# A change to a kernel

A Trainium2 kernel in raw Bass. Each change is traced through the code before it is run; then its result is given, and at the end why.

## The inputs

From the reference program:

~~~python
kernel_name = 'mk_gnn_resnorm_d1_gnn_r32_fa42e3'
_drawn_inputs = setup_inputs
def setup_inputs(seed: int=0):
    np.random.seed(seed)
    _w = jnp.asarray
    def _rec_inputs():
        import jax
        import jax.numpy as jnp
        _gk = jax.random.key(seed)
        x = -0.000202 + 1 * jax.random.normal(jax.random.fold_in(_gk, 1), (3125, 64), jnp.float32)
        _s = jax.random.randint(jax.random.fold_in(_gk, 2), (50000,), 0, 3125, jnp.int32)
        _d = jax.random.randint(jax.random.fold_in(_gk, 3), (50000,), 0, 3125, jnp.int32)
        _loop = jnp.arange(3125, dtype=jnp.int32)
        src = jnp.concatenate([_s, _d, _loop])
        dst = jnp.concatenate([_d, _s, _loop])
        _o = jnp.argsort(dst, stable=True)
        src = src[_o]
        dst = dst[_o]
        edge_type_16 = jax.random.randint(jax.random.fold_in(_gk, 12), (103125,), 0, 16, jnp.int32)
        return (x, src, dst, edge_type_16)
    x, src, dst, edge_type_16 = _rec_inputs()
    def _L0_gnn_setup():
        import jax, jax.numpy as jnp
        import numpy as np
        N_NODES = 3125
        N_EDGES = 31250
        D_IN = 64
        D_OUT = 64
        N_RELS = 16
        key = jax.random.key(seed)
        k1, k2, k3, k4, k5 = jax.random.split(key, 5)
        feat = jax.random.normal(k1, (N_NODES, D_IN), dtype=jnp.float32)
        weight = jax.random.normal(k2, (N_RELS, D_IN, D_OUT), dtype=jnp.float32) * 0.05
        src = jax.random.randint(k3, (N_EDGES,), 0, N_NODES)
        dst = jax.random.randint(k4, (N_EDGES,), 0, N_NODES)
        etypes = jax.random.randint(k5, (N_EDGES,), 0, N_RELS)
        return {'feat': feat, 'weight': weight, 'src': src, 'dst': dst, 'etypes': etypes}
    _L0_gnn_all = _L0_gnn_setup()
    _L0_gnn_in = {k: v for k, v in _L0_gnn_all.items() if k in ('weight',)}
    del _L0_gnn_all
    return {'x': x, 'src': src, 'dst': dst, 'edge_type_16': edge_type_16, 'L0_gnn_weight': _L0_gnn_in['weight']}
def setup_inputs(seed=0):
    import zlib
    import numpy as np
    out = dict(_drawn_inputs(seed))
    spreads = {}
    factors = {}
    for name, (base, spread) in spreads.items():
        noise = np.random.default_rng([zlib.crc32(name.encode()), seed]).standard_normal(out[name].shape)
        drawn = base * np.exp(spread * noise) if base else spread * noise
        out[name] = jnp.asarray(drawn.astype(out[name].dtype))
    for name, factor in factors.items():
        out[name] = (out[name] * factor).astype(out[name].dtype)
    return out
~~~

## The kernel

This version passes the check below. Parts that the changes do not touch are left out, as marked.

~~~python
import concourse.bass as bass
from concourse import mybir
from contextlib import ExitStack
def gnn_resnorm(nc, x, src, dst, etype, weight, out):
    f32, i32, f16, bf16 = mybir.dt.float32, mybir.dt.int32, mybir.dt.float16, mybir.dt.bfloat16
    ALU, ACT, AX = mybir.AluOpType, mybir.ActivationFunctionType, mybir.AxisListType
    PE_ENG, DVE_ENG = mybir.EngineType.PE, mybir.EngineType.DVE
    N, D = x.shape
    R = weight.shape[0]
    E = src.shape[0]
    P = 128
    GT = 13
    OWN = (3, 3)
    LATE = GT - 3
    assert max(OWN) <= 3
    HALF = (0, 7, GT)
    TILES = -(-E // P)
    G = TILES // GT
    assert G * GT == TILES and G % 2 == 0
    LAST = G // 2 - 1
    ROW = GT * P
    REAL = E - (G - 1) * ROW
    PAD = ROW - REAL
    WIN = 7
    KEYS = WIN * R
    SPAN = 512 // R
    FAR = float(1 << 20)
    EPS = 1e-5
    NP = 125
    NB = N // NP
    assert NP * NB == N
    MID = N // 2
    OUTW = N + SPAN
    PW = 16
    SPLIT = 3
    RP = SPLIT + 1
    CUT = 3
    CUTW = [-(-n * P // (2 * CUT)) * 2 for n in OWN]
    OWNW = [CUT * w for w in CUTW]
    GAP = 2
    APICK = 5
    VPICK = NB - APICK
    XHALF = (0, 13, NB)
    XB = 4
    XT = -(-NB // XB)
    YCUT = (0, 8, 16, 21, NB)
    YT = len(YCUT) - 1
    YB = 8
    NQ = 112
    GQ = 48
    PARTS = ((0, NQ), (NQ, NP))
    RQ = R // 2
    x_parts = nc.dram_tensor("x_parts", [N, RP * D], bf16, kind="Internal").ap()
    ctx = ExitStack()
    with ctx:
        def sb(name, shape, dt=f32):
            return ctx.enter_context(nc.sbuf_tensor(name, shape, dt))
        def sem(name):
            return ctx.enter_context(nc.semaphore(name))
        def sem2(name):
            return [sem(f"{name}{u}") for u in range(2)]
        src_i = sb("src_i", [G, ROW], i32)
# ... lines 63 to 84 left out
        ident = sb("ident", [P, P])
# ... lines 86 to 88 left out
        w_pair = sb("w_pair", [2 * D, RQ, D])
# ... lines 90 to 93 left out
        rows = sb("rows", [P, 2, GT, RP * D], bf16)
# ... lines 95 to 97 left out
        pick_all = [sb(f"pick{u}", [P, NB * OWNW[u]], bf16) for u in range(2)]
        pick = [pick_all[u][0:NP, :].rearrange("p (b e) -> p b e", b=NB) for u in range(2)]
        away = sb("away", [NP, APICK, max(OWNW)], bf16)
        node_neg = sb("node_neg", [NP, NB])
        one = sb("one", [NP, 1])
        aggT = sb("aggT", [2 * D, 2, 2 * SPAN, RQ])
        y, sq = x_sb, x_rest
        w_mean = sb("w_mean", [2 * D, RQ])
        x_mean = sb("x_mean", [NP, NB])
        sqsum = sb("sqsum", [NP, NB])
        var = sb("var", [NP, NB])
        std = sb("std", [NP, NB])
        rstd = sb("rstd", [NP, NB])
# ... lines 111 to 122 left out
        agg = [ctx.enter_context(nc.psum_tensor(f"agg{u}", [P, 2, 512], f32)) for u in range(2)]
        rel = ctx.enter_context(nc.psum_tensor("rel", [P, 512], f32))
        own = [ctx.enter_context(nc.psum_tensor(f"own{h}", [P, 512], f32)) for h in range(3)]
# ... lines 126 to 135 left out
        xT_done, xT_taken = sem("xT_done"), sem("xT_taken")
        gidx_ready, rows_in, late_in = sem2("gidx_ready"), sem2("rows_in"), sem2("late_in")
        src_b_in, src_h_ready, pick_ready = sem2("src_b_in"), sem2("src_h_ready"), sem2("pick_ready")
        away_ready, act_pick_ready = sem("away_ready"), sem2("act_pick_ready")
        own_done, own_rows = sem2("own_done"), sem2("own_rows")
        onehot_ready, agg_ready, agg_copied = sem2("onehot_ready"), sem2("agg_ready"), sem2("agg_copied")
        rel_ready, rel_added = sem2("rel_ready"), sem("rel_added")
        out_zeroed, w_centered, x_centered = sem("out_zeroed"), sem("w_centered"), sem("x_centered")
        table_loaded = sem("table_loaded")
        y_done, sq_done, sqsum_done = sem("y_done"), sem("sq_done"), sem("sqsum_done")
        var_done, std_done, rstd_done = sem("var_done"), sem("std_done"), sem("rstd_done")
        y_ready, out_done = sem("y_ready"), sem("out_done")
        g_prep, g_setT, g_set, g_w_in = sem("g_prep"), sem("g_setT"), sem("g_set"), sem("g_w_in")
# ... lines 149 to 154 left out
        def tile_view(t):
            return t[:, :].rearrange("g (j e) -> g j e", e=P)
        def group_loop(eng, body, first=0, last=LAST + 1):
            if first == 0:
                body(0)
                first = 1
            with eng.Fori(first, last) as i:
                body(i)
        def y_bank(n):
            bank = (own[0], own[1], own[2], rel)[n]
            k = YCUT[n + 1] - YCUT[n]
            return bank[0:NP, 0:k * D].rearrange("p (b d) -> p b d", d=D)
        def is_first(i):
            return isinstance(i, int) and i == 0
        def go_general(eng):
            eng.wait_ge(any_set, 1)
            v = nc.values_load_multi_w_load_instructions(any_far[0:1, 0:1], engines=[eng.engine], min_val=0, max_val=int(FAR),
                                                         skip_runtime_bounds_check_because="zero or FAR")[1][0]
            return eng.If(v > 0)
        @block.sync
        def _(sp):
            def load(tile, a, s, pad_src):
                for g0, g1 in ((0, GQ), (GQ, G - 1)):
                    sp.dma_start(tile[g0:g1, :], a[g0 * ROW:g1 * ROW].rearrange("(g e) -> g e", e=ROW)).then_inc(s, 16)
                sp.dma_start(tile[G - 1:G, 0:REAL], a[(G - 1) * ROW:E].rearrange("(o e) -> o e", o=1)).then_inc(s, 16)
                sp.dma_start(tile[G - 1:G, REAL:ROW], pad_src).then_inc(s, 16)
            def row(a):
                return a[E - PAD:E].rearrange("(o e) -> o e", o=1)
            def spread_sources(i, u):
                if not is_first(i):
                    sp.wait_ge(src_h_ready[u], i)
                a = src[bass.ds(i * (2 * ROW) + u * ROW, OWNW[u])]
                sp.dma_start(src_b[u][:, :], a.rearrange("(o e) -> o e", o=1).to_broadcast([P, OWNW[u]])).then_inc(src_b_in[u], 16)
# ... lines 188 to 202 left out
            def turn(i):
                spread_sources(i, 0)
                spread_sources(i, 1)
# ... lines 206 to 220 left out
        def _(pool):
            pool.memset(far_i[:, :], -int(FAR)).then_inc(far_set, 1)
            pool.memset(ident[:, :], 0.0).then_inc(ident_zero, 1)
            pool.iota(ramp[:, :, 0:R], pattern=[[R, WIN], [1, R]], base=0, channel_multiplier=0,
                      allow_small_or_imprecise_dtypes=True).then_inc(const_set, 1)
            pool.wait_ge(ident_zero, 1)
            pool.affine_select(out=ident[:, :], in_=ident[:, :], compare_op=ALU.not_equal, fill=1.0,
# ... lines 228 to 230 left out
            pool.iota(node_neg[:, :], pattern=[[-1, NB]], base=MID, channel_multiplier=-NB,
                      allow_small_or_imprecise_dtypes=True).then_inc(const_set, 1)
            pool.memset(one[:, :], 1.0).then_inc(const_set, 1)
            pool.memset(zeros[:, :], 0.0).then_inc(zeros_set, 1)
            pool.memset(outT[:, :], 0.0).then_inc(out_zeroed, 1)
            pool.wait_ge(x_in[0], 32)
            pool.tensor_copy(xp[:, 0:XHALF[1], RP - 1, :], x_sb[:, 0:XHALF[1], :]).then_inc(again_done[0], 1)
            pool.wait_ge(parts_out, 64)
            def fetch(i, u):
                if not is_first(i):
                    pool.wait_ge(agg_ready[u], i)
                pool.wait_ge(gidx_ready[u], i + 1)
                pool.nop(nofuse=True)
                for j in range(OWN[u], GT):
                    pool.indirect_dma_start(
                        rows[:, u, j, :], None, x_parts,
                        bass.IndirectOffsetOnAxis(ap=gidx[:, u, j:j + 1], axis=0)).then_inc(rows_in[u] if j < LATE else late_in[u], 16)
            def turn(i):
                fetch(i, 0)
                fetch(i, 1)
            group_loop(pool, turn)
            with go_general(pool):
                pool.iota(g_ramp[:, :, :], pattern=[[1, NB], [NB, NP]], base=0, channel_multiplier=0,
                          allow_small_or_imprecise_dtypes=True).then_inc(g_set, 1)
                with pool.Fori(0, TILES) as t:
                    pool.wait_ge(g_idx_ready, t + 1)
# ... lines 257 to 260 left out
        def _(act):
# ... lines 262 to 265 left out
            for n in range(2):
                b0, b1 = XHALF[n], XHALF[n + 1]
                act.wait_ge(x_in[n], 32)
                act.activation(xp[:, b0:b1, 0, :], x_sb[:, b0:b1, :], ACT.Copy).then_inc(high_done, 1)
            for n in range(2):
                b0, b1 = XHALF[n], XHALF[n + 1]
                act.wait_ge(rest_done, n + 1)
                act.activation(xp[:, b0:b1, 1, :], x_rest[:, b0:b1, :], ACT.Copy).then_inc(middle_done, 1)
            act.activation(xp[:, XHALF[1]:NB, RP - 1, :], x_sb[:, XHALF[1]:NB, :], ACT.Copy).then_inc(again_done[1], 1)
            act.wait_ge(srcT_done, 1)
            iv = idx[:, :].rearrange("p (g j) -> p j g", j=GT)
            for n, (j0, j1) in enumerate(((0, 8), (8, GT))):
                act.activation(iv[:, j0:j1, :], own[n][:, 0:(j1 - j0) * G].rearrange("p (j g) -> p j g", g=G), ACT.Copy).then_inc(idx_done, 1)
            act.wait_ge(idx_done, 2)
            def group_indices(i, u):
                if not is_first(i):
                    act.wait_ge(late_in[u], i * (16 * (GT - LATE)))
                act.activation(gidx[:, u, :], idx[:, bass.ds(i * (2 * GT) + u * GT, GT)], ACT.Copy).then_inc(gidx_ready[u], 1)
            def narrow_sources(i, u):
                act.wait_ge(src_b_in[u], (i + 1) * 16)
                if not is_first(i):
                    act.wait_ge(pick_ready[u], i * VPICK)
                    act.wait_ge(act_pick_ready[u], i)
                act.activation(src_h[u][:, :, 0:CUTW[u]], src_b[u][0:NP, :].rearrange("p (c w) -> p c w", c=CUT), ACT.Copy, bias=-float(MID)).then_inc(src_h_ready[u], 1)
            def clear_agg(u):
                act.activation(agg[u][:, :, :], zeros[:, :].rearrange("p (h k) -> p h k", h=2), ACT.Copy).then_inc(agg_copied[u], 1)
            def take_agg(i, u):
                act.wait_ge(agg_ready[u], i + 1)
                if not is_first(i):
                    act.wait_ge(rel_ready[u], i)
                for q in range(2):
                    act.activation(aggT[q * D:(q + 1) * D, u, :, :],
                                   agg[u][q * D:(q + 1) * D, :, :].rearrange("d h (n r two) -> d (h n) r two", r=RQ, two=2)[:, :, :, q],
                                   ACT.Copy).then_inc(agg_copied[u], 1)
                act.wait_ge(agg_copied[u], i * 3 + 3)
                clear_agg(u)
            def act_picks(i, u, part):
                if part == 0:
                    if not is_first(i):
                        act.wait_ge(own_done[u], i * OWN[u])
                        act.wait_ge(act_pick_ready[u], i)
                        act.wait_ge(act_pick_ready[1 - u], i + u)
                    elif u == 1:
                        act.wait_ge(act_pick_ready[0], 1)
                    act.wait_ge(src_h_ready[u], i + 1)
                cuts = (0, APICK // 2, APICK)
                b0, b1 = cuts[part % 2], cuts[part % 2 + 1]
                if part < 2:
                    for b in range(b0, b1):
                        last = act.activation(away[:, b, 0:OWNW[u]].rearrange("p (c w) -> p c w", c=CUT), src_h[u][:, :, 0:CUTW[u]], ACT.Abs,
                                              bias=node_neg[:, VPICK + b:VPICK + b + 1])
                    last.then_inc(away_ready, 1)
                else:
                    act.wait_ge(away_ready, i * 4 + (2 * u + part - 1))
                    for b in range(b0, b1):
                        last = act.activation(pick[u][:, VPICK + b, :], away[:, b, 0:OWNW[u]], ACT.Relu, bias=one[:, :], scale=-1.0)
                    if part == 3:
                        last.then_inc(act_pick_ready[u], 1)
            def take_own(i, u, between=lambda h: None):
                for h in range(OWN[u]):
                    act.wait_ge(own_done[u], i * OWN[u] + (h + 1))
                    act.activation(rows[:, u, h, 0:SPLIT * D], own[h % 3][:, 0:SPLIT * D], ACT.Copy).then_inc(own_rows[u], 1)
                    act.activation(rows[:, u, h, SPLIT * D:RP * D], own[h % 3][:, 0:D], ACT.Copy).then_inc(own_rows[u], 1)
                    between(h)
            group_indices(0, 0)
            group_indices(0, 1)
            act.wait_ge(et_in, 64)
            act.activation(et_f[:, :], et_i[:, :], ACT.Copy).then_inc(et_cast, 1)
            narrow_sources(0, 0)
            act.wait_ge(const_set, 5)
# ... lines 336 to 339 left out
            for n, (j0, j1) in enumerate(((0, 8), (8, GT))):
                act.activation(kv[:, j0:j1, :], agg[1][:, n, 0:(j1 - j0) * G].rearrange("p (j g) -> p j g", g=G), ACT.Copy).then_inc(krel_done, 1)
            act_picks(0, 0, 3)
            narrow_sources(0, 1)
            act.wait_ge(zeros_set, 1)
            clear_agg(0)
            act_picks(0, 1, 0)
            act_picks(0, 1, 1)
            take_own(0, 0)
            act_picks(0, 1, 2)
            act_picks(0, 1, 3)
            act.wait_ge(krel_done, 2)
            clear_agg(1)
            def turn(i, more=True):
                if more:
                    narrow_sources(i + 1, 0)
                    group_indices(i + 1, 0)
                take_agg(i, 0)
                take_own(i, 1, lambda h: act_picks(i + 1, 0, h) if more else None)
                if more:
                    act_picks(i + 1, 0, 3)
                if more:
                    narrow_sources(i + 1, 1)
                    group_indices(i + 1, 1)
                take_agg(i, 1)
                if more:
                    take_own(i + 1, 0, lambda h: act_picks(i + 1, 1, h))
                    act_picks(i + 1, 1, 3)
            group_loop(act, turn, last=LAST)
            turn(LAST, more=False)
            with go_general(act):
                with act.Fori(0, TILES) as t:
                    act.wait_ge(g_step, t + 1)
                    act.activation(g_idx[:, :], idx[:, bass.ds(t, 1)], ACT.Copy).then_inc(g_idx_ready, 1)
                    act.wait_ge(g_T_done, t + 1)
                    act.activation(g_rowsT[:, :], rel[0:D, 0:P], ACT.Copy).then_inc(g_T_taken, 1)
            act.activation(std[:, 0:1], one[:, :], ACT.Sqrt).then_inc(table_loaded, 1)
            act.wait_ge(table_loaded, 1)
# ... lines 378 to 387 left out
        def _(dve):
            v = nc.vector
            def picks(i, u):
                dve.wait_ge(src_h_ready[u], i + 1)
                if not is_first(i):
                    dve.wait_ge(own_done[u], i * OWN[u])
                for b in range(VPICK):
                    v.tensor_scalar(pick[u][:, b, :], src_h[u][:, :, 0:CUTW[u]], node[:, b:b + 1], None, ALU.is_equal).then_inc(pick_ready[u], 1)
            steps = [0]
            def step(ins):
                steps[0] += 1
                ins.then_inc(prep, 1)
            def settle():
                dve.wait_ge(prep, steps[0])
# ... lines 402 to 423 left out
            settle()
            v.tensor_scalar(par[:, 0:GT], start[:, :], float(R), None, ALU.mult).then_inc(par_set, 1)
            v.tensor_copy(par[:, GT:GT + 2], base[:, :]).then_inc(par_set, 1)
            for h in range(2):
# ... lines 428 to 433 left out
            settle()
            v.tensor_reduce(par[:, GT + 2:PW], far[:, :], AX.X, ALU.max).then_inc(par_set, 1)
            step(v.scalar_tensor_tensor(shift[:, :], wstart[:, :], float(R), far[:, :], ALU.mult, ALU.add))
            settle()
# ... lines 438 to 445 left out
            dve.wait_ge(krel_done, 2)
            def onehots(i, u):
                if not is_first(i):
                    dve.wait_ge(agg_ready[u], i)
                for j in range(GT):
                    last = v.tensor_scalar(onehot[:, u, j, :], ramp[:, :, 0:R],
                                           krel[:, bass.ds(i * (2 * GT) + (u * GT + j), 1)], None, ALU.is_equal)
                last.then_inc(onehot_ready[u], 1)
            def half_starts(i, u):
                return nc.values_load_multi_w_load_instructions(
                    par_row[0:1, bass.ds(i * (2 * PW) + (u * PW + GT), 2)], engines=[DVE_ENG], min_val=0, max_val=N - 1,
                    skip_runtime_bounds_check_because="a node index of the edge list")[1]
            def add_rel(i, u, at):
                if is_first(i) and u == 0:
                    dve.wait_ge(out_zeroed, 1)
                dve.wait_ge(rel_ready[u], i + 1)
                for h in range(2):
                    if not (is_first(i) and u == 0 and h == 0):
                        dve.wait_ge(rel_added, i * 4 + (2 * u + h))
                    o = outT[:, bass.ds(at[h], SPAN)]
                    v.tensor_tensor(o, o, rel[0:D, h * SPAN:(h + 1) * SPAN], ALU.add).then_inc(rel_added, 1)
            onehots(0, 0)
            picks(0, 1)
            def take_mean(t, mean, done, n):
                v.tensor_reduce(mean[:, :], t[:, :, :], AX.X, ALU.add).then_inc(done, 1)
                dve.wait_ge(done, 1)
                v.scalar_tensor_tensor(t[:, :, :], mean[:, :].rearrange("p (b o) -> p b o", o=1).to_broadcast([t.shape[0], n, D]),
                                       -1.0 / D, t[:, :, :], ALU.mult, ALU.add).then_inc(done, 1)
            dve.wait_ge(w_in, 32)
            take_mean(w_pair, w_mean, w_centered, RQ)
            dve.wait_ge(par_in, 16)
            def add_x():
                ov = outT[:, 0:N].rearrange("d (p b) -> d b p", b=NB)
                dve.wait_ge(rel_added, 4 * LAST + 2)
                for n in range(XT):
                    b0, k = n * XB, min(XB, NB - n * XB)
                    dve.wait_ge(xT_done, n + 1)
                    o = ov[:, b0:b0 + k, :]
                    v.tensor_tensor(o, o, own[n % 3][0:D, 0:k * NP].rearrange("d (b p) -> d b p", p=NP), ALU.add).then_inc(xT_taken, 1)
                dve.wait_ge(xT_taken, XT)
            def turn(i, more=True):
                at = [half_starts(i, u) for u in range(2)]
                if not more:
                    dve.wait_ge(again_done[0], 1)
                    dve.wait_ge(again_done[1], 1)
                    take_mean(x_sb, x_mean, x_centered, NB)
                onehots(i, 1)
                if more:
                    picks(i + 1, 0)
                add_rel(i, 0, at[0])
                if not more:
                    add_x()
                if more:
                    onehots(i + 1, 0)
                    picks(i + 1, 1)
                add_rel(i, 1, at[1])
            group_loop(dve, turn, last=LAST)
            v.tensor_reduce(any_far[:, :], par_row[:, :].rearrange("o (g w) -> o g w", w=PW)[:, :, PW - 1:PW].rearrange("o g w -> o (g w)"),
                            AX.X, ALU.max).then_inc(any_set, 1)
            turn(LAST, more=False)
            def finish(n):
                b0, b1 = YCUT[n], YCUT[n + 1]
                dve.wait_ge(std_done, n + 1)
                v.reciprocal(rstd[:, b0:b1], std[:, b0:b1]).then_inc(rstd_done, 1)
                dve.wait_ge(rstd_done, n + 1)
                v.tensor_tensor(y[:, b0:b1, :], y_bank(n),
                                rstd[:, b0:b1].rearrange("p (b o) -> p b o", o=1).to_broadcast([NP, b1 - b0, D]),
                                ALU.mult).then_inc(y_ready, 1)
            with go_general(dve):
                dve.wait_ge(g_w_in, 16)
                g_mean = sqsum[0:D, 0:R]
                v.tensor_reduce(g_mean, g_w[:, :, :], AX.X, ALU.add).then_inc(g_w_centered, 1)
                dve.wait_ge(g_w_centered, 1)
                v.scalar_tensor_tensor(g_w[:, :, :], g_mean.rearrange("p (b o) -> p b o", o=1).to_broadcast([D, R, D]),
                                       -1.0 / D, g_w[:, :, :], ALU.mult, ALU.add).then_inc(g_w_centered, 1)
                v.tensor_scalar(shift[:, :], far[:, :], -FAR, None, ALU.add).then_inc(g_prep, 1)
                dve.wait_ge(g_prep, 1)
                v.tensor_tensor(tile_view(g_dst_f), tile_view(dst_f),
                                shift[:, :].rearrange("g (j o) -> g j o", o=1).to_broadcast([G, GT, P]), ALU.add).then_inc(g_prep, 1)
                for n, a in enumerate((g_dst, g_et)):
                    av = a[:, :].rearrange("p (g j) -> p j g", j=GT)
                    dve.wait_ge(g_setT, n + 1)
                    for m, (j0, j1) in enumerate(((0, 8), (8, GT))):
                        v.tensor_copy(av[:, j0:j1, :], own[m][:, 0:(j1 - j0) * G].rearrange("p (j g) -> p j g", g=G)).then_inc(g_set, 1)
                dve.wait_ge(own_done[1], (LAST + 1) * OWN[1])
                dve.wait_ge(g_set, 5)
                v.memset(g_msg[:, :], 0.0).then_inc(g_step, 1)
                with dve.Fori(0, TILES) as t:
                    dve.wait_ge(g_step, t + 1)
                    v.tensor_scalar(g_rel[:, :], ramp[:, 0, 0:R], g_et[:, bass.ds(t, 1)], None, ALU.is_equal).then_inc(g_msg_ready, 1)
                    v.tensor_scalar(g_hot[:, :, :], g_ramp[:, :, :], g_dst[:, bass.ds(t, 1)], None, ALU.is_equal).then_inc(g_msg_ready, 1)
                    dve.wait_ge(g_msg_ready, t * 5 + 1)
                    dve.wait_ge(g_all_done, t + 1)
# ... lines 539 to 543 left out
                    dve.wait_ge(g_msg_ready, t * 5 + 4)
                    v.tensor_reduce(g_msg[:, :], g_all[:, :, :].rearrange("p r d -> p d r"), AX.X, ALU.add).then_inc(g_msg_ready, 1)
                dve.wait_ge(g_added, 1)
                yv = y[:, :, :].rearrange("p b d -> p (b d)")
# ... lines 548 to 550 left out
                ov = outT[:, 0:N].rearrange("d (p b) -> d b p", b=NB)
                dve.wait_ge(rel_added, 2 * G)
                for n in range(XT):
                    b0, k = n * XB, min(XB, NB - n * XB)
                    dve.wait_ge(g_sumT, n + 1)
                    o = ov[:, b0:b0 + k, :]
                    v.tensor_tensor(o, o, own[n % 3][0:D, 0:k * NP].rearrange("d (b p) -> d b p", p=NP), ALU.add).then_inc(g_final, 1)
            for n in range(YT):
                b0, b1 = YCUT[n], YCUT[n + 1]
                dve.wait_ge(sq_done, n + 1)
                v.tensor_reduce(sqsum[:, b0:b1], sq[:, b0:b1, :], AX.X, ALU.add).then_inc(sqsum_done, 1)
                dve.wait_ge(sqsum_done, n + 1)
                v.tensor_scalar(var[:, b0:b1], sqsum[:, b0:b1], 1.0 / D, EPS, ALU.mult, ALU.add).then_inc(var_done, 1)
                if n >= 1:
                    finish(n - 1)
            finish(YT - 1)
        @block.tensor
        def _(pe):
            def edge_transposes(a, banks, done):
                for j in range(GT):
                    last = nc.tensor.transpose(banks[j // 8][:, (j % 8) * G:(j % 8 + 1) * G],
                                               a[:, j * P:(j + 1) * P], ident[0:G, 0:G])
                last.then_inc(done, 1)
            pe.wait_ge(const_set, 5)
            pe.wait_ge(src_cast, 1)
            edge_transposes(src_f, own[0:2], srcT_done)
            def fetch_own(i, u):
                if not is_first(i):
                    pe.wait_ge(pick_ready[u], (i + 1) * VPICK)
                    pe.wait_ge(act_pick_ready[u], i + 1)
                if u == 1:
                    pe.wait_ge(own_rows[0], (i + 1) * (2 * OWN[0]))
                elif not is_first(i):
                    pe.wait_ge(own_rows[1], i * (2 * OWN[1]))
                def product(h, b):
                    return nc.tensor.matmul(own[h][:, 0:SPLIT * D], pick[u][:, b, h * P:(h + 1) * P],
                                            xp[:, b, 0:SPLIT, :].rearrange("p s d -> p (s d)"), start=(b == 0), stop=(b == NB - 1))
                if is_first(i):
                    for b in range(NB):
                        if b < VPICK:
                            pe.wait_ge(pick_ready[u], b + 1)
                        elif b == VPICK:
                            pe.wait_ge(act_pick_ready[u], 1)
                        for h in range(OWN[u]):
                            last = product(h, b)
                            if b == NB - 1:
                                last.then_inc(own_done[u], 1)
                else:
                    for h in range(OWN[u]):
                        for b in range(NB):
                            last = product(h, b)
                        last.then_inc(own_done[u], 1)
            def window_starts(i, u):
                return nc.values_load_multi_w_load_instructions(
                    par_row[0:1, bass.ds(i * (2 * PW) + u * PW, GT)], engines=[PE_ENG], min_val=0, max_val=(SPAN - WIN) * R,
                    skip_runtime_bounds_check_because="clamped when it was worked out")[1]
            def aggregate(i, u, at):
                pe.wait_ge(agg_copied[u], i * 3 + 1)
                pe.wait_ge(onehot_ready[u], i + 1)
                pe.wait_ge(own_rows[u], (i + 1) * (2 * OWN[u]))
                for j in range(GT):
                    if j == OWN[u]:
                        pe.wait_ge(rows_in[u], (i + 1) * (16 * (LATE - OWN[u])))
                    if j == LATE:
                        pe.wait_ge(late_in[u], (i + 1) * (16 * (GT - LATE)))
                    for s in range(SPLIT):
                        last = nc.tensor.matmul(
                            agg[u][:, int(j >= HALF[1]), bass.ds(at[j], KEYS)],
                            rows[:, u, j, s * D:(s + 2) * D], onehot[:, u, j, :],
                            start=(j in HALF and s == 0), stop=(j + 1 in HALF and s == SPLIT - 1), skip_group_check=True)
                last.then_inc(agg_ready[u], 1)
            def relate(i, u):
                pe.wait_ge(agg_copied[u], i * 3 + 3)
                if not (is_first(i) and u == 0):
                    pe.wait_ge(rel_added, i * 4 + 2 * u)
                for q in range(RQ):
                    last = nc.tensor.matmul(rel[0:D, 0:2 * SPAN], w_pair[:, q, :], aggT[:, u, :, q],
                                            start=(q == 0), stop=(q == RQ - 1))
                last.then_inc(rel_ready[u], 1)
            pe.wait_ge(idx_done, 2)
            pe.wait_ge(krel_cast, 1)
            edge_transposes(krel_f, (agg[1][:, 0, :], agg[1][:, 1, :]), krelT_done)
            fetch_own(0, 0)
            pe.wait_ge(par_in, 16)
            aggregate(0, 0, window_starts(0, 0))
            def transpose_x(n0, n1):
                pe.wait_ge(x_centered, 2)
                pe.wait_ge(own_rows[1], (LAST + 1) * (2 * OWN[1]))
                for n in range(n0, n1):
                    if n >= 3:
                        pe.wait_ge(xT_taken, n - 2)
                    for b in range(n * XB, min((n + 1) * XB, NB)):
                        c = (b - n * XB) * NP
                        last = nc.tensor.transpose(own[n % 3][0:D, c:c + NP], x_sb[:, b, :], ident[0:NP, 0:NP])
                    last.then_inc(xT_done, 1)
            def turn(i, more=True):
                at = window_starts(i, 1)
                fetch_own(i, 1)
                if is_first(i):
                    pe.wait_ge(w_centered, 2)
                relate(i, 0)
                if not more:
                    transpose_x(0, 3)
                aggregate(i, 1, at)
                if not more:
                    transpose_x(3, XT)
                if more:
                    at = window_starts(i + 1, 0)
                    fetch_own(i + 1, 0)
                relate(i, 1)
                if more:
                    aggregate(i + 1, 0, at)
            group_loop(pe, turn, last=LAST)
            turn(LAST, more=False)
            with go_general(pe):
                pe.wait_ge(g_prep, 2)
                pe.wait_ge(xT_taken, XT)
                pe.wait_ge(agg_copied[0], (LAST + 1) * 3 + 1)
                pe.wait_ge(agg_copied[1], (LAST + 1) * 3 + 1)
                edge_transposes(g_dst_f, own[0:2], g_setT)
                pe.wait_ge(g_set, 3)
# ... lines 672 to 676 left out
                with pe.Fori(0, TILES) as t:
                    pe.wait_ge(g_rows_in, (t + 1) * 16)
                    pe.nop(nofuse=True)
                    nc.tensor.transpose(rel[0:D, 0:P], g_rows[:, :], ident[:, :]).then_inc(g_T_done, 1)
                    pe.wait_ge(g_T_taken, t + 1)
                    pe.nop(nofuse=True)
# ... lines 683 to 690 left out
                    last.then_inc(g_step, 1)
                nc.tensor.matmul(rel[0:D, 0:D], zeros[:, 0:D], zeros[:, 0:D], start=True, stop=True).then_inc(g_added, 1)
                for n in range(XT):
                    pe.wait_ge(g_sum, -(-min((n + 1) * XB, NB) // YB))
# ... lines 695 to 700 left out
                pe.wait_ge(g_final, XT)
            pe.wait_ge(rel_added, 2 * G)
            pe.wait_ge(xT_taken, XT)
            yv = outT[:, 0:N].rearrange("d (p b) -> d b p", b=NB)
# ... lines 705 to 708 left out
def kernel(x, src, dst, edge_type_16, L0_gnn_weight):
    import numpy as np
    import concourse.bacc as bacc
    from concourse import mybir as mb
    from concourse.bass_utils import run_bass_kernel_spmd
    nc = bacc.Bacc("TRN2", target_bir_lowering=False, num_devices=1)
    arrays = {"x": x, "src": src, "dst": dst, "edge_type": edge_type_16, "weight": L0_gnn_weight}
    arrays = {f"in_{k}": np.ascontiguousarray(v) for k, v in arrays.items()}
    args = [nc.dram_tensor(k, v.shape, mb.dt.from_np(v.dtype), kind="ExternalInput").ap() for k, v in arrays.items()]
    out = nc.dram_tensor("out", arrays["in_x"].shape, mb.dt.float32, kind="ExternalOutput").ap()
    gnn_resnorm(nc, *args, out)
    return run_bass_kernel_spmd(nc, [arrays], core_ids=[0]).results[0]["out"]
~~~

## The check

Each version is built for the chip and then run in the instruction-level simulator with its race detector on. The run must end, and the outputs must be finite and agree with the reference within bounds. A version can fail by a data race, a semaphore race, a deadlock, NaN or inf, wrong values, a read of memory that it has not written, or a refusal by the build. The simulator fills memory that was never written with NaN and refuses most reads of bytes that still belong to an earlier tile. The race detector takes semaphore waits and drains, with what follows from them, as order. Queue order serves between TensorE's matmuls and transposes, except in the row-tile case below; on another engine it does not order a compute instruction's write after an earlier compute instruction's read, whatever the distance. It also counts as data races, when nothing orders them, two engines on one PSUM bank and 32-partition quadrant, reads included; two matmuls from different row tiles of one tiling mode into one bank and quadrant; and two Pool instructions in which different Q7 cores both read or both write the same 16 partitions, the cores being counted from each operand's start partition. A wait on an engine's compute instruction covers its earlier compute instructions. Most reads of SBUF or PSUM bytes last written under another tensor's name are refused, padding included.

## Change 1, to the kernel above

~~~diff
--- before.py
+++ after.py
@@ -10,9 +10,9 @@
     E = src.shape[0]
     P = 128
     GT = 13
-    OWN = (3, 3)
+    OWN = (4, 3)
     LATE = GT - 3
-    assert max(OWN) <= 3
+    assert OWN == (4, 3)
     HALF = (0, 7, GT)
     TILES = -(-E // P)
     G = TILES // GT
@@ -24,6 +24,7 @@
     WIN = 7
     KEYS = WIN * R
     SPAN = 512 // R
+    assert 4 * SPAN == P
     FAR = float(1 << 20)
     EPS = 1e-5
     NP = 125
@@ -101,6 +102,7 @@
         node_neg = sb("node_neg", [NP, NB])
         one = sb("one", [NP, 1])
         aggT = sb("aggT", [2 * D, 2, 2 * SPAN, RQ])
+        rel_rows = sb("rel_rows", [4 * SPAN, D])
         y, sq = x_sb, x_rest
         w_mean = sb("w_mean", [2 * D, RQ])
         x_mean = sb("x_mean", [NP, NB])
@@ -139,7 +141,7 @@
         away_ready, act_pick_ready = sem("away_ready"), sem2("act_pick_ready")
         own_done, own_rows = sem2("own_done"), sem2("own_rows")
         onehot_ready, agg_ready, agg_copied = sem2("onehot_ready"), sem2("agg_ready"), sem2("agg_copied")
-        rel_ready, rel_added = sem2("rel_ready"), sem("rel_added")
+        rel_ready, rel_taken, relT_ready, rel_added = sem("rel_ready"), sem("rel_taken"), sem("relT_ready"), sem("rel_added")
         out_zeroed, w_centered, x_centered = sem("out_zeroed"), sem("w_centered"), sem("x_centered")
         table_loaded = sem("table_loaded")
         y_done, sq_done, sqsum_done = sem("y_done"), sem("sq_done"), sem("sqsum_done")
@@ -160,6 +162,12 @@
                 first = 1
             with eng.Fori(first, last) as i:
                 body(i)
+        def own_slot(u, h):
+            bank = (own[0], own[0], own[1], own[1], own[2], own[2], rel)[u * OWN[0] + h]
+            c = (0, 256, 0, 256, 0, 256, 256)[u * OWN[0] + h]
+            return bank[:, c:c + SPLIT * D]
+        def own_pair(k):
+            return own[k][:, :].rearrange("p (h c) -> p h c", h=2)
         def y_bank(n):
             bank = (own[0], own[1], own[2], rel)[n]
             k = YCUT[n + 1] - YCUT[n]
@@ -292,7 +300,7 @@
             def take_agg(i, u):
                 act.wait_ge(agg_ready[u], i + 1)
                 if not is_first(i):
-                    act.wait_ge(rel_ready[u], i)
+                    act.wait_ge(rel_ready, i)
                 for q in range(2):
                     act.activation(aggT[q * D:(q + 1) * D, u, :, :],
                                    agg[u][q * D:(q + 1) * D, :, :].rearrange("d h (n r two) -> d (h n) r two", r=RQ, two=2)[:, :, :, q],
@@ -321,12 +329,20 @@
                         last = act.activation(pick[u][:, VPICK + b, :], away[:, b, 0:OWNW[u]], ACT.Relu, bias=one[:, :], scale=-1.0)
                     if part == 3:
                         last.then_inc(act_pick_ready[u], 1)
-            def take_own(i, u, between=lambda h: None):
-                for h in range(OWN[u]):
-                    act.wait_ge(own_done[u], i * OWN[u] + (h + 1))
-                    act.activation(rows[:, u, h, 0:SPLIT * D], own[h % 3][:, 0:SPLIT * D], ACT.Copy).then_inc(own_rows[u], 1)
-                    act.activation(rows[:, u, h, SPLIT * D:RP * D], own[h % 3][:, 0:D], ACT.Copy).then_inc(own_rows[u], 1)
-                    between(h)
+            def take_pair(i, u, k):
+                act.wait_ge(own_done[u], i * OWN[u] + (2 * k + 2))
+                pair = own_pair(2 * u + k)
+                act.activation(rows[:, u, 2 * k:2 * k + 2, 0:SPLIT * D], pair[:, :, 0:SPLIT * D], ACT.Copy).then_inc(own_rows[u], 1)
+                act.activation(rows[:, u, 2 * k:2 * k + 2, SPLIT * D:RP * D], pair[:, :, 0:D], ACT.Copy).then_inc(own_rows[u], 1)
+            def take_last(i):
+                act.wait_ge(own_done[1], (i + 1) * OWN[1])
+                act.activation(rows[:, 1, 2, 0:SPLIT * D], own_slot(1, 2), ACT.Copy).then_inc(own_rows[1], 1)
+                act.activation(rows[:, 1, 2, SPLIT * D:RP * D], own_slot(1, 2)[:, 0:D], ACT.Copy).then_inc(own_rows[1], 1)
+            def take_rel(i):
+                act.wait_ge(rel_ready, i + 1)
+                if not is_first(i):
+                    act.wait_ge(relT_ready, i)
+                act.activation(rel_rows[:, :], rel[:, 0:D], ACT.Copy).then_inc(rel_taken, 1)
             group_indices(0, 0)
             group_indices(0, 1)
             act.wait_ge(et_in, 64)
@@ -345,7 +361,8 @@
             clear_agg(0)
             act_picks(0, 1, 0)
             act_picks(0, 1, 1)
-            take_own(0, 0)
+            take_pair(0, 0, 0)
+            take_pair(0, 0, 1)
             act_picks(0, 1, 2)
             act_picks(0, 1, 3)
             act.wait_ge(krel_done, 2)
@@ -353,20 +370,33 @@
             def turn(i, more=True):
                 if more:
                     narrow_sources(i + 1, 0)
+                    act_picks(i + 1, 0, 0)
+                take_pair(i, 1, 0)
+                if more:
+                    act_picks(i + 1, 0, 1)
+                take_last(i)
+                if more:
+                    act_picks(i + 1, 0, 2)
+                if not is_first(i):
+                    take_rel(i - 1)
+                if more:
+                    act_picks(i + 1, 0, 3)
+                take_agg(i, 0)
+                if more:
                     group_indices(i + 1, 0)
-                take_agg(i, 0)
-                take_own(i, 1, lambda h: act_picks(i + 1, 0, h) if more else None)
-                if more:
-                    act_picks(i + 1, 0, 3)
-                if more:
                     narrow_sources(i + 1, 1)
+                    act_picks(i + 1, 1, 0)
+                    take_pair(i + 1, 0, 0)
+                    act_picks(i + 1, 1, 1)
+                    act_picks(i + 1, 1, 2)
+                    take_pair(i + 1, 0, 1)
+                    act_picks(i + 1, 1, 3)
+                take_agg(i, 1)
+                if more:
                     group_indices(i + 1, 1)
-                take_agg(i, 1)
-                if more:
-                    take_own(i + 1, 0, lambda h: act_picks(i + 1, 1, h))
-                    act_picks(i + 1, 1, 3)
             group_loop(act, turn, last=LAST)
             turn(LAST, more=False)
+            take_rel(LAST)
             with go_general(act):
                 with act.Fori(0, TILES) as t:
                     act.wait_ge(g_step, t + 1)
@@ -455,15 +485,14 @@
                 return nc.values_load_multi_w_load_instructions(
                     par_row[0:1, bass.ds(i * (2 * PW) + (u * PW + GT), 2)], engines=[DVE_ENG], min_val=0, max_val=N - 1,
                     skip_runtime_bounds_check_because="a node index of the edge list")[1]
-            def add_rel(i, u, at):
-                if is_first(i) and u == 0:
-                    dve.wait_ge(out_zeroed, 1)
-                dve.wait_ge(rel_ready[u], i + 1)
-                for h in range(2):
-                    if not (is_first(i) and u == 0 and h == 0):
-                        dve.wait_ge(rel_added, i * 4 + (2 * u + h))
+            def add_rel(i):
+                at = [a for u in range(2) for a in half_starts(i, u)]
+                dve.wait_ge(relT_ready, i + 1)
+                for h in range(4):
+                    if not (is_first(i) and h == 0):
+                        dve.wait_ge(rel_added, i * 4 + h)
                     o = outT[:, bass.ds(at[h], SPAN)]
-                    v.tensor_tensor(o, o, rel[0:D, h * SPAN:(h + 1) * SPAN], ALU.add).then_inc(rel_added, 1)
+                    v.tensor_tensor(o, o, rel[0:D, D + h * SPAN:D + (h + 1) * SPAN], ALU.add).then_inc(rel_added, 1)
             onehots(0, 0)
             picks(0, 1)
             def take_mean(t, mean, done, n):
@@ -476,29 +505,30 @@
             dve.wait_ge(par_in, 16)
             def add_x():
                 ov = outT[:, 0:N].rearrange("d (p b) -> d b p", b=NB)
-                dve.wait_ge(rel_added, 4 * LAST + 2)
+                dve.wait_ge(rel_added, 4 * LAST)
                 for n in range(XT):
                     b0, k = n * XB, min(XB, NB - n * XB)
                     dve.wait_ge(xT_done, n + 1)
                     o = ov[:, b0:b0 + k, :]
                     v.tensor_tensor(o, o, own[n % 3][0:D, 0:k * NP].rearrange("d (b p) -> d b p", p=NP), ALU.add).then_inc(xT_taken, 1)
                 dve.wait_ge(xT_taken, XT)
+            dve.wait_ge(out_zeroed, 1)
             def turn(i, more=True):
-                at = [half_starts(i, u) for u in range(2)]
-                if not more:
+                if more:
+                    picks(i + 1, 0)
+                else:
                     dve.wait_ge(again_done[0], 1)
                     dve.wait_ge(again_done[1], 1)
                     take_mean(x_sb, x_mean, x_centered, NB)
                 onehots(i, 1)
-                if more:
-                    picks(i + 1, 0)
-                add_rel(i, 0, at[0])
-                if not more:
+                if not is_first(i):
+                    add_rel(i - 1)
+                if more:
+                    picks(i + 1, 1)
+                    onehots(i + 1, 0)
+                else:
                     add_x()
-                if more:
-                    onehots(i + 1, 0)
-                    picks(i + 1, 1)
-                add_rel(i, 1, at[1])
+                    add_rel(i)
             group_loop(dve, turn, last=LAST)
             v.tensor_reduce(any_far[:, :], par_row[:, :].rearrange("o (g w) -> o g w", w=PW)[:, :, PW - 1:PW].rearrange("o g w -> o (g w)"),
                             AX.X, ALU.max).then_inc(any_set, 1)
@@ -578,28 +608,19 @@
                 if not is_first(i):
                     pe.wait_ge(pick_ready[u], (i + 1) * VPICK)
                     pe.wait_ge(act_pick_ready[u], i + 1)
-                if u == 1:
-                    pe.wait_ge(own_rows[0], (i + 1) * (2 * OWN[0]))
-                elif not is_first(i):
-                    pe.wait_ge(own_rows[1], i * (2 * OWN[1]))
+                if not is_first(i):
+                    pe.wait_ge(own_rows[u], i * 4)
                 def product(h, b):
-                    return nc.tensor.matmul(own[h][:, 0:SPLIT * D], pick[u][:, b, h * P:(h + 1) * P],
+                    return nc.tensor.matmul(own_slot(u, h), pick[u][:, b, h * P:(h + 1) * P],
                                             xp[:, b, 0:SPLIT, :].rearrange("p s d -> p (s d)"), start=(b == 0), stop=(b == NB - 1))
-                if is_first(i):
+                for h in range(OWN[u]):
                     for b in range(NB):
-                        if b < VPICK:
+                        if is_first(i) and h == 0 and b < VPICK:
                             pe.wait_ge(pick_ready[u], b + 1)
-                        elif b == VPICK:
+                        elif is_first(i) and h == 0 and b == VPICK:
                             pe.wait_ge(act_pick_ready[u], 1)
-                        for h in range(OWN[u]):
-                            last = product(h, b)
-                            if b == NB - 1:
-                                last.then_inc(own_done[u], 1)
-                else:
-                    for h in range(OWN[u]):
-                        for b in range(NB):
-                            last = product(h, b)
-                        last.then_inc(own_done[u], 1)
+                        last = product(h, b)
+                    last.then_inc(own_done[u], 1)
             def window_starts(i, u):
                 return nc.values_load_multi_w_load_instructions(
                     par_row[0:1, bass.ds(i * (2 * PW) + u * PW, GT)], engines=[PE_ENG], min_val=0, max_val=(SPAN - WIN) * R,
@@ -607,7 +628,7 @@
             def aggregate(i, u, at):
                 pe.wait_ge(agg_copied[u], i * 3 + 1)
                 pe.wait_ge(onehot_ready[u], i + 1)
-                pe.wait_ge(own_rows[u], (i + 1) * (2 * OWN[u]))
+                pe.wait_ge(own_rows[u], (i + 1) * 4)
                 for j in range(GT):
                     if j == OWN[u]:
                         pe.wait_ge(rows_in[u], (i + 1) * (16 * (LATE - OWN[u])))
@@ -619,23 +640,30 @@
                             rows[:, u, j, s * D:(s + 2) * D], onehot[:, u, j, :],
                             start=(j in HALF and s == 0), stop=(j + 1 in HALF and s == SPLIT - 1), skip_group_check=True)
                 last.then_inc(agg_ready[u], 1)
-            def relate(i, u):
-                pe.wait_ge(agg_copied[u], i * 3 + 3)
-                if not (is_first(i) and u == 0):
-                    pe.wait_ge(rel_added, i * 4 + 2 * u)
+            def relate(i):
+                for u in range(2):
+                    pe.wait_ge(agg_copied[u], i * 3 + 3)
+                if not is_first(i):
+                    pe.wait_ge(rel_taken, i)
+                av = aggT[:, :, :, :].rearrange("d u n r -> d (u n) r")
                 for q in range(RQ):
-                    last = nc.tensor.matmul(rel[0:D, 0:2 * SPAN], w_pair[:, q, :], aggT[:, u, :, q],
-                                            start=(q == 0), stop=(q == RQ - 1))
-                last.then_inc(rel_ready[u], 1)
+                    last = nc.tensor.matmul(rel[:, 0:D], av[:, :, q], w_pair[:, q, :], start=(q == 0), stop=(q == RQ - 1))
+                last.then_inc(rel_ready, 1)
+            def turn_rel(i):
+                pe.wait_ge(rel_taken, i + 1)
+                if not is_first(i):
+                    pe.wait_ge(rel_added, i * 4)
+                pe.nop(nofuse=True)
+                nc.tensor.transpose(rel[0:D, D:D + P], rel_rows[:, :], ident[:, :]).then_inc(relT_ready, 1)
             pe.wait_ge(idx_done, 2)
             pe.wait_ge(krel_cast, 1)
             edge_transposes(krel_f, (agg[1][:, 0, :], agg[1][:, 1, :]), krelT_done)
             fetch_own(0, 0)
             pe.wait_ge(par_in, 16)
-            aggregate(0, 0, window_starts(0, 0))
             def transpose_x(n0, n1):
                 pe.wait_ge(x_centered, 2)
-                pe.wait_ge(own_rows[1], (LAST + 1) * (2 * OWN[1]))
+                for u in range(2):
+                    pe.wait_ge(own_rows[u], (LAST + 1) * 4)
                 for n in range(n0, n1):
                     if n >= 3:
                         pe.wait_ge(xT_taken, n - 2)
@@ -644,22 +672,23 @@
                         last = nc.tensor.transpose(own[n % 3][0:D, c:c + NP], x_sb[:, b, :], ident[0:NP, 0:NP])
                     last.then_inc(xT_done, 1)
             def turn(i, more=True):
-                at = window_starts(i, 1)
                 fetch_own(i, 1)
+                if not is_first(i):
+                    relate(i - 1)
+                aggregate(i, 0, window_starts(i, 0))
+                if not is_first(i):
+                    turn_rel(i - 1)
+                if more:
+                    fetch_own(i + 1, 0)
+                else:
+                    transpose_x(0, 3)
+                aggregate(i, 1, window_starts(i, 1))
                 if is_first(i):
                     pe.wait_ge(w_centered, 2)
-                relate(i, 0)
-                if not more:
-                    transpose_x(0, 3)
-                aggregate(i, 1, at)
                 if not more:
                     transpose_x(3, XT)
-                if more:
-                    at = window_starts(i + 1, 0)
-                    fetch_own(i + 1, 0)
-                relate(i, 1)
-                if more:
-                    aggregate(i + 1, 0, at)
+                    relate(i)
+                    turn_rel(i)
             group_loop(pe, turn, last=LAST)
             turn(LAST, more=False)
             with go_general(pe):
~~~

### Trace

1. The hunks, in order.
- `OWN = (4, 3)`: `CUTW` becomes [172, 128] and `OWNW` [516, 384], which resizes `pick_all`, `away`, `src_b` and `src_h`.
- `assert 4 * SPAN == P`: 4·32 = 128.
- New SBUF tile `rel_rows` [128, 64] fp32.
- `rel_ready` becomes one semaphore; `rel_taken` and `relT_ready` are new.
- `own_slot` and `own_pair`: two slots per `own` bank, and slot (1, 2) in `rel` columns 256:448.
- `take_agg` waits on the single `rel_ready`.
- `take_pair`, `take_last` and `take_rel` replace `take_own`.
- The ACT prologue calls `take_pair` twice and `turn` is reordered.
- `add_rel` does four adds from `rel[0:D, 64:192]` after `relT_ready`.
- `add_x` waits on `rel_added >= 4*LAST`; the DVE `turn` is reordered.
- `fetch_own` loops h outside b and waits on `own_rows[u] >= i*4`.
- `aggregate`, `relate`, the new `turn_rel`, `transpose_x` and the PE `turn` change.

2. Constants and build. E = 103125, TILES = 806, G = 62, LAST = 30. `pick[0]` has 516 columns per block and h = 3 reads 384:512, in range. The new `relate` takes `av[:, :, q]` as the stationary operand, [128, 128] fp32 with step RQ = 8, and `w_pair[:, q, :]` [128, 64] as the moving one, into `rel[:, 0:64]`. The shapes agree. The transpose turns [128, 64] into `rel[0:64, 64:192]` with a 128×128 `ident`. SBUF growth is about 6.6 KiB for `pick0`, 1.3 KiB for `away` and 256 bytes for `rel_rows`. The `src_b` and `src_h` declarations are left out, so no total can be formed.

3. Accumulation groups in shared banks. Slots (0,0) and (0,1) share `own[0]`. The Trainium skill, "PSUM — Partial Sum Buffer", states that a `first_mm` matmul clears the written-bits of the whole bank but not its data. With h outside b, group h = 0 finishes all 25 matmuls before h = 1 starts, so the sums stay intact. `take_pair(i, 0, 0)` waits on `own_done[0] >= i*4 + 2`, after both groups in that bank, while PE goes on in `own[1]`. `take_pair(i, 1, 0)` reads `own[2]` after `own_done[1] >= i*3 + 2`, while PE writes `rel`. These pairs touch different banks.

4. `own_rows` counts. u = 0 gets two `take_pair` calls, 4 per trip. u = 1 gets `take_pair` and `take_last`, 4 per trip. The waits `i*4` and `(i+1)*4` match, and `fetch_own(i, u)` rewrites its banks only after the previous trip's copies.

5. Users of bank `rel` in the trips after the change. PE writes columns 256:448 (`fetch_own(i, 1)`, h = 2), 0:64 (`relate`) and 64:192 on partitions 0:64 (`turn_rel`). ACT reads 256:448 (`take_last`) and 0:64 (`take_rel`). DVE reads 64:192 on partitions 0:64 (`add_rel`). The same page states that two engines on one bank and quadrant collide even at disjoint columns, so each pair needs a semaphore order.

6. Trip 0. PE runs `fetch_own(0, 1)`, `aggregate(0, 0)`, `fetch_own(1, 0)` and `aggregate(0, 1)`. ACT runs `take_last(0)` after `own_done[1] >= 3`. No other engine touches `rel` in this trip. `aggregate(0, 0)` needs `agg_copied[0] >= 1`, `onehot_ready[0] >= 1` and `own_rows[0] >= 4`, all raised in the prologues.

7. Trip 1: is `relate(0)` ordered against `take_last(1)`? The PE order is `fetch_own(1, 1)`, whose last matmul raises `own_done[1]` to 6, then directly `relate(i - 1)`. The waits in `relate(0)` are `agg_copied[u] >= 3`, met by `take_agg(0, 0)` and `take_agg(0, 1)` in ACT's trip 0. In ACT's trip 1, `take_last(1)` waits only on `own_done[1] >= 6` and then reads `rel[:, 256:448]`.
- `relate(0)` does not precede it: ACT first waits on `rel_ready` in `take_rel(0)`, which is issued after `take_last(1)`.
- `take_last(1)` does not precede `relate(0)`: PE's wait in `fetch_own(1, 1)` is `own_rows[1] >= 4`, covering only `take_last(0)`, and the wait for 8 comes in `aggregate(1, 1)`.
- The `rel_taken` wait, where traced, asks for i − 1 = 0 here. At a middle trip, `relate(14)` waits `rel_taken >= 14`, given by `take_rel(13)` in ACT's trip 14, before `take_last(15)`.

So PE writes `rel[:, 0:64]` on all four quadrants with nothing ordering it against ACT's read of the same bank. That is a bank conflict, in every trip from 1 to 30.

8. Trip 2: `add_rel(0)` against `fetch_own(2, 1)`. DVE's trip 1 runs `add_rel(0)` and then `picks(2, 1)`. `fetch_own(2, 1)` waits `pick_ready[1] >= 3*VPICK`, which covers the earlier DVE reads of `rel`. That closes it. `relate(1)` follows on PE, so it is also after `add_rel(0)`.

9. `add_rel(0)` against ACT. It follows `relT_ready >= 1`, which follows `rel_taken >= 1`, so `take_last(1)` and `take_rel(0)` are complete. The next ACT read, `take_last(2)`, follows `own_done[1] >= 9`, behind step 8's chain. `rel_rows` is written by `take_rel` before `turn_rel` reads it, and rewritten only after `relT_ready >= i`. These are ordered.

10. Loop tracing. `group_loop` passes a register i to `turn`, so `add_rel(i - 1)` and `relate(i - 1)` see `is_first` false. At trip 1 their waits become `rel_added >= 0` and `rel_taken >= 0`, which pass at once. What the builder does with `i - 1` expressions is not shown.

11. `w_pair`. PE waits `w_centered >= 2` at the end of trip 0, before `relate(0)`. The read is covered.

12. Deadlock test. In trip 1, ACT's `take_rel(0)` needs `relate(0)`, which needs only trip-0 copies. `take_agg(1, 0)` needs `aggregate(1, 0)`, whose `onehots(1, 0)` ends DVE's trip 0 after `agg_ready[0] >= 1`. `act_picks(2, 0, 0)` needs `own_done[0] >= 8`, raised in PE's trip 0. DVE's `add_rel(0)` needs `turn_rel(0)`, which PE reaches without it. In trip 30, `transpose_x(0, 3)` follows `turn_rel(29)`, `add_x` follows `add_rel(29)` at `rel_added` = 120, and `add_rel(30)` brings it to 124 = 2G. No cycle appears.

13. Weighing. Counts, accumulation groups and first writes hold, and no deadlock shows. The fault of step 7 is structural: no semaphore chain joins `relate(i - 1)` and `take_last(i)` in either direction, so it stands on every schedule and is first met in trip 1. A build refusal for space stays a small unknown. The forecast is a data race, a PSUM bank conflict on `rel` between TensorE and ScalarE.

Verdict before the run: it fails with a data race (chance of passing: 4 in 100).

### Result

The version failed with a data race.

~~~text
PsumBankConflict: PSUM bank conflict (core 0): Activation READ(rel) and the earlier PE WRITE(rel) both use PSUM bank 4, partitions 0-31, and nothing orders them: the earlier instruction is PE instruction #462 and engine Activation is only synchronized with PE instructions through #454.
Prior Instruction I-2037 :  PE Matmult out=[dt.float32@rel_set:[[512, 128], [1, 64]]] in=[dt.float32@w_pair_set+448:[[512, 128], [1, 64]], dt.float32@aggT_set+7:[[1024, 128], [8, 128]]] start_tensor_calc=False stop_tensor_calc=True tile_size=(128, 128) tile_position=(0, 0)  update:S[rel_ready]++1
Current Instruction I-468 : ACT Activation wait:S[own_done1]>=R[Activation_tmp_465] out=[dt.bfloat16@rows_set+3840:[[6656, 128], [1, 192]]] in=[dt.float32@rel_set+256:[[512, 128], [1, 192]], 0, 1, 0] func=ActivationFunctionType.Copy  update:S[own_rows1]++1
~~~

## Trying a fix

Step 7 already found this: `rel_set+256` under `own_done1` is `take_last(i)`, PE #462 is the last matmul of `relate(i - 1)`, and ACT's knowledge stops at #454. PE must wait for that trip's `own_rows[1]` copies; waiting the other way would still leave the matmuls racing.

~~~diff
--- before.py
+++ after.py
@@ -675,4 +675,5 @@
                 fetch_own(i, 1)
                 if not is_first(i):
+                    pe.wait_ge(own_rows[1], (i + 1) * 4)
                     relate(i - 1)
                 aggregate(i, 0, window_starts(i, 0))
~~~

`take_pair` and `take_last` raise `own_rows[1]` by 4 a trip, so `(i + 1) * 4` covers the read before `relate(i - 1)` writes. ACT reaches them needing only `fetch_own(i, 1)` and earlier work, before `take_rel(i - 1)`, so no cycle appears. `relate(LAST)` already follows the wait in `transpose_x`. Other users of `rel` stay ordered by the waits they already had, among them those on `rel_taken`, `relT_ready` and `pick_ready`. A fault behind left-out lines is the remaining risk; a pass is likely. Chance of passing: 87 in 100.

The patched version passed the check.

The run confirms the patch in the simulator; the patched version was not run on a chip. The wait is before `relate(i - 1)` and orders that pair, so it cures the fault and keeps the shared slots. It gives up the overlap of `relate(i - 1)` with ACT's copies. "waiting the other way would still leave the matmuls racing" is false: `act.wait_ge(rel_ready, i)` in `take_last(i)` after the first trip would order the read after them.

## Why change 1 failed

The rule comes from the Trainium skill, "PSUM — Partial Sum Buffer": two engines on one bank and quadrant at once collide even at disjoint columns. Before the change `take_own` read only `own` banks, so the `relate` matmuls never met ACT's copies.

By that page a chip would be harmed whenever the two accesses overlap in time: status 1004 and wrong reads (not run).

The trace in hindsight. Step 7 decided it: it paired the two accesses in bank `rel` and found no order in either direction. One figure in step 2 is off: `pick0` grows by 25·132·2 = 6600 bytes, which is about 6.4 KiB and not 6.6 KiB; nothing rested on it. The message comes from the simulator, so the build accepted the space (left open in steps 2 and 13) and the `i - 1` register expressions (left open in step 10). Step 6's "No other engine touches `rel`" rested partly on left-out prologue lines; the prologue increments it cited are printed (`clear_agg(0)`, `onehots(0, 0)` and the two `take_pair(0, 0, k)` calls). The trace named no second fault, and the run of the patched version showed none.

To carry over. When a change packs a new PSUM slot into spare columns of a bank already in use, list every engine's access to that bank and quadrant. For each reader, check that the PE writes issued after its awaited increment are also ordered against it.
